# A change to a kernel

A Trainium2 kernel in raw Bass. Each change is traced through the code before it is run; then its result is given, and at the end why.

## The inputs

From the reference program:

~~~python
kernel_name = 'mk_flamingo_gated_d1_seqx_r4_7d5304'
~~~

The reference program's inputs, by name, type and shape:

~~~text
x: float32 [16, 128, 256]
ctx_1024: float32 [16, 128, 256]
g_xattn: float32 [1]
g_ffn: float32 [1]
L0_xattn_Wq: float32 [256, 256]
L0_xattn_Wk: float32 [256, 256]
L0_xattn_Wv: float32 [256, 256]
L0_xattn_Wo: float32 [256, 256]
L0_xattn_bo: float32 [256]
L0_ffn_controller: float32 [256, 32, 4]
L0_ffn_f1: float32 [256, 32, 4, 32]
L0_ffn_bias: float32 [32, 4, 32]
L0_ffn_f2: float32 [32, 4, 32, 256]
~~~

## The kernel

This version passes the check below. Parts that the changes do not touch are left out, as marked.

~~~python
from contextlib import ExitStack
import concourse.bass as bass
from concourse import mybir
F32 = mybir.dt.float32
F32R = mybir.dt.float32r
I32 = mybir.dt.int32
BF16 = mybir.dt.bfloat16
ALU = mybir.AluOpType
ACT = mybir.ActivationFunctionType
AX_X = mybir.AxisListType.X
P = 128
NB = 16
E = 256
KH = E // P
H = 16
D = E // H
HC = 4
NC = H // HC
DP = 32
VP = 3 * D
NE, NS, F = 32, 4, 32
SLOTS = NE * NS
T = 32
NG = P // T
GROUPS = NB * NG
# ... lines 26 to 43 stand in the diff
NEG = -(2.0 ** 100)
def build(nc, x, ctxT, wattn, gbo, ctrl, wexp, constf, out):
    with ExitStack() as ctx, ExitStack() as early:
        def sb(name, shape, dt=F32):
            return ctx.enter_context(nc.sbuf_tensor(name, shape, dt))
        def sb_att(name, shape, dt=F32):
            return early.enter_context(nc.sbuf_tensor(name, shape, dt))
        def sem(name):
            return ctx.enter_context(nc.semaphore(name))
        banks = ctx.enter_context(nc.psum_tensor("banks", [P, 8, 512], F32))
        bank = [banks[:, i, :] for i in range(8)]
        cf = sb("cf", [P, P + HC + P + NG + DP])
        ident = cf[:, 0:P]
        tie = cf[:, P + HC:P + HC + P]
        groupmask = cf[:, P + HC + P:P + HC + P + NG]
# ... lines 59 to 80 left out
        permT = sb("permT", [P, NB, P])
        permb = sb("permb", [P, 2, NG, P], F32R)
        hb = sb("hb", [P, HR, GROUPS])
        ys = sb("ys", [P, 2, NG, E])
        wh = sb_att("wh", [P, 4, KH, E], F32R)
# ... lines 86 to 91 stand in the diff
        onh = sb_att("onh", [P, KH, P], F32R)
        onl = sb_att("onl", [P, KH, P], F32R)
        cTh = sb_att("cTh", [P, CR, 2, KH, P], F32R)
        cTl = sb_att("cTl", [P, CR, 2, KH, P], F32R)
        cT = sb_att("cT", [P, 2, 2, KH, P])
        xTh = sb_att("xTh", [P, 2, KH, P], F32R)
        xTl = sb_att("xTl", [P, 2, KH, P], F32R)
        w = sb_att("w", [P, 4, KH, E])
        qp = sb_att("qp", [P, PARTS, 2 * E], BF16)
        kp = sb_att("kp", [P, PARTS, 2 * E], BF16)
        qr = sb_att("qr", [P, 2 * E])
        kr = sb_att("kr", [P, 2 * E])
        qst = sb_att("qst", [P, STACKS, H, 2, P], BF16)
        kst = sb_att("kst", [P, STACKS, H, 2, P], BF16)
        nmax = sb_att("nmax", [P, 2, H])
        nrest = sb_att("nrest", [P, 2, H])
        npart = sb_att("npart", [P, PARTS, H], BF16)
        nT = sb_att("nT", [PARTS * H, 2, P], BF16)
        early.close()
        wx = sb("wx", [P, NE, KH * P + E + 1])
        routed = sb("routed", [P, KH, SLOTS, GROUPS])
# ... lines 113 to 119 stand in the diff
        ctrl_ready = sem("ctrl_ready")
        gates_loaded = sem("gates_loaded")
        w_loaded = [sem(f"w_loaded{i}") for i in range(4)]
        ctx_loaded = [sem(f"ctx_loaded{i}") for i in range(2)]
        wx_loaded = [sem(f"wx_loaded{i}") for i in range(NE)]
# ... lines 125 to 130 stand in the diff
        act_warm = sem("act_warm")
        stats_ready = sem("stats_ready")
        tanh_ready = sem("tanh_ready")
        bo_ready = sem("bo_ready")
        xn_ready = sem("xn_ready")
# ... lines 136 to 142 left out
        kr_ready = sem("kr_ready")
# ... lines 144 to 146 left out
        k_stacked = [sem(f"k_stacked{i}") for i in range(STACKS)]
        q_done = sem("q_done")
        qh_ready = sem("qh_ready")
        qr_ready = sem("qr_ready")
        qm_ready = sem("qm_ready")
        ql_ready = sem("ql_ready")
        q_kept = sem("q_kept")
        q_stacked = [sem(f"q_stacked{i}") for i in range(STACKS)]
        v_done = sem("v_done")
        v_ready = sem("v_ready")
        s_done = sem("s_done")
        max_ready = sem("max_ready")
        np_step = sem("np_step")
        np_ready = sem("np_ready")
        nT_done = sem("nT_done")
        nT_ready = sem("nT_ready")
        rows_loaded = [sem(f"rows_loaded{i}") for i in range(2)]
# ... lines 164 to 170 left out
        onl_ready = sem("onl_ready")
        y_done = sem("y_done")
        xb_ready = sem("xb_ready")
        x1_ready = sem("x1_ready")
        rn_ready = sem("rn_ready")
# ... lines 176 to 197 left out
        c_done = sem("c_done")
        yo_ready = sem("yo_ready")
        BS, BT, BO, BA, BB = bank[0:2], bank[2:4], bank[4:6], bank[6], bank[7]
        K, Q, V, WO = 0, 1, 2, 3
        block = ctx.enter_context(nc.Block())
# ... lines 203 to 209 stand in the diff
                    sp.wait_ge(c_ready, g - 1)
                sp.dma_start(cT[:, g % 2], ctxT[2 * g:2 * g + 2].rearrange("b p k t -> p b k t"))\
                    .then_inc(ctx_loaded[g % 2], 16)
            def keep_rows(rows, parts, g, mid, low, kept):
                sp.wait_ge(mid, g + 1)
                sp.wait_ge(low, g + 1)
                sp.dma_start(rows[g].rearrange("t r c -> r t c"), parts[:, :, :]).then_inc(kept, 16)
            def stack(st, rows, g, order, kept, stacked):
                sp.wait_ge(kept, 16 * (g + 1))
                if g >= STACKS:
                    sp.wait_ge(t_done, 2 * NC * (g - STACKS + 1))
                at = 0
                for lo, hi in order:
                    n = (hi - lo) * D
# ... lines 224 to 229 stand in the diff
                keep_rows(k_rows, kp, g, km_ready, kl_ready, k_kept)
            def stack_q(g):
                stack(qst, q_rows, g, ((0, 3), (0, 2), (0, 1)), q_kept, q_stacked[g % STACKS])
            def stack_k(g):
# ... lines 234 to 259 stand in the diff
            sp.wait_ge(x1_ready, NB)
            for e in range(NE):
                sp.dma_start(wx[:, e], wexp[e]).then_inc(wx_loaded[e], 16)
            for b in range(NB):
                sp.wait_ge(yo_ready, b + 1)
                sp.dma_start(out[b], xs[:, b, :]).then_inc(stored, 16)
            sp.wait_ge(stored, 16 * NB)
        @block.gpsimd
        def _(pool):
# ... lines 269 to 277 left out
            def context_low(g):
                pool.wait_ge(c_high, g + 1)
                pool.tensor_tensor(cTl[:, g % CR], cT[:, g % 2], cTh[:, g % CR].bitcast(F32), ALU.subtract)\
                    .then_inc(c_ready, 1)
            def low_part(parts, i, rest, mid, g, mid_ready, ready):
                pool.wait_ge(mid_ready, g + 1)
                pool.tensor_tensor(parts[:, i, :], rest[:, :], parts[:, mid, :], ALU.subtract).then_inc(ready, 1)
            def weight_low(m):
                pool.wait_ge(w_high, m + 1)
                pool.tensor_tensor(wl[:, m], w[:, m], wh[:, m].bitcast(F32), ALU.subtract).then_inc(w_low[m], 1)
            def bias_x(b):
                pool.wait_ge(xn_ready, b + 1)
                pool.tensor_tensor(xs[:, b, :], xs[:, b, :], bo_sb[:, :], ALU.add).then_inc(xb_ready, 1)
            def drop_above(n):
                pool.wait_ge(p_ready, n + 1)
# ... lines 293 to 298 stand in the diff
                    pool.wait_ge(y_done, b)
                pool.tensor_tensor(onl[:, :, :], on[:, :, :], onh[:, :, :].bitcast(F32), ALU.subtract)\
                    .then_inc(onl_ready, 1)
            def split_rows(b, k4):
                pool.wait_ge(rh_ready, b + 1)
                pool.tensor_tensor(rl[:, k4], xn[:, k4], rh[:, k4].bitcast(F32), ALU.subtract).then_inc(rl_ready, 1)
# ... lines 305 to 341 stand in the diff
                    split_rows(b + 3, (b + 3) % 4)
        @block.tensor
        def _(pe):
            def transpose_x(g, to):
                pe.wait_ge(xn_ready, 2 * g + 2)
                for b in range(2):
                    for h in range(KH):
                        o = (b * KH + h) * P
                        last = pe.transpose(to[:, o:o + P], xn[:, (2 * g + b) % 4, h * P:(h + 1) * P], ident)
                last.then_inc(xT_done, 1)
            def project(to, m, high, low, o, done=None):
                parts = [(wt[:, m, i, o * P:(o + 1) * P], src[:, :, i, :])
                         for i in range(KH) for wt, src in ((wh, high), (wh, low), (wl, high))]
                for q, (stationary, moving) in enumerate(parts):
# ... lines 356 to 359 left out
            def project_k(g, o, to):
                if o == 0:
                    pe.wait_ge(c_ready, g + 1)
                project(to, K, cTh[:, g % CR], cTl[:, g % CR], o, k_done if o == KH - 1 else None)
            def project_q(g, o, to):
                if o == 0:
                    pe.wait_ge(xTh_ready, g + 1)
                    pe.wait_ge(xTl_ready, g + 1)
                project(to, Q, xTh, xTl, o, q_done if o == KH - 1 else None)
            def project_rows(to, high, low, m, done):
                parts = [(src[:, i, :], wt[:, m, i, :])
                         for i in range(KH) for src, wt in ((high, wh), (high, wl), (low, wh))]
                for q, (stationary, moving) in enumerate(parts):
                    last = pe.matmul(to[:, 0:E], stationary, moving, start=(q == 0), stop=(q == len(parts) - 1))
                last.then_inc(done, 1)
            def project_v(b):
                g = b // 2
                if b == 0:
                    pe.wait_ge(w_low[V], 1)
                pe.wait_ge(nT_ready, b + 1)
                project_rows(BB, cTh[:, g % CR, b % 2], cTl[:, g % CR, b % 2], V, v_done)
# ... lines 381 to 387 stand in the diff
                o, e = (n % NC) // 2, n % 2
                return n // NC, [(4 * e + j) * 2 + o for j in range(HC)]
            def scores(n):
                b, idx = heads(n)
                g = b // 2
                if n % 8 == 0:
                    pe.wait_ge(q_stacked[g % STACKS], 48 * (g // STACKS + 1))
                    pe.wait_ge(k_stacked[g % STACKS], 48 * (g // STACKS + 1))
                if n >= 2:
                    pe.wait_ge(max_ready, n - 1)
                to = BS[n % 2]
                pe.matmul(to[:, :], identb, causal, start=True, stop=False, skip_group_check=True)
                for j, h in enumerate(idx):
                    last = pe.matmul(to[:, j * P:(j + 1) * P], qst[0:SROWS, g % STACKS, h, b % 2, :],
                                     kst[0:SROWS, g % STACKS, h, b % 2, :], start=False, stop=True,
                                     skip_group_check=True)
                last.then_inc(s_done, 1)
            def scores_less_max(n):
# ... lines 406 to 412 stand in the diff
                for j, h in enumerate(idx):
                    last = pe.matmul(to[:, j * P:(j + 1) * P], kst[0:TROWS, g % STACKS, h, b % 2, :],
                                     qst[0:TROWS, g % STACKS, h, b % 2, :], start=True, stop=True)
# ... lines 416 to 423 stand in the diff
                b, (o, e) = n // NC, ((n % NC) // 2, n % 2)
                if n % NC == 0:
                    pe.wait_ge(v_ready, b + 1)
                    if b >= 2:
                        pe.wait_ge(on_ready, b - 1)
# ... lines 429 to 437 left out
            BR, BL, BP = bank[0], bank[1], (bank[2], bank[7])
            BD = ((bank[5], bank[6]), (bank[3], bank[4]))
            def transpose_r(b):
                pe.wait_ge(rn_ready, b + 1)
# ... lines 442 to 448 left out
                for h in range(KH):
                    last = pe.matmul(BL[:, 0:P], ctrl_sb[:, h, :], rT[:, h, :], start=(h == 0), stop=(h == KH - 1))
                last.then_inc(lg_done, 1)
            def spread(b):
                pe.wait_ge(perm_ready, b + 1)
# ... lines 454 to 476 stand in the diff
                    if n == LT:
                        pe.wait_ge(qr_ready, 2)
# ... lines 479 to 510 stand in the diff
            spread(0)
            def route(b):
                k = b % 2
                if b + 2 < NB:
                    logits(b + 2)
                if b + 3 < NB:
                    transpose_r(b + 3)
                if b + 1 < NB:
                    if b == 0:
                        pe.wait_ge(x1_ready, NB)
# ... lines 521 to 525 left out
                for h in range(KH):
                    for q, part in enumerate((rh, rl)):
# ... lines 528 to 532 left out
            def expert_in(e):
# ... lines 534 to 539 left out
                for h in range(KH):
                    for s in range(NS):
                        last = pe.matmul(bank[e % HR][s * F:(s + 1) * F, 0:GROUPS],
# ... lines 543 to 546 left out
            def expert_out(p):
# ... lines 548 to 552 left out
                for e in (2 * p, 2 * p + 1):
                    for h in range(KH):
                        for s in range(NS):
                            o = h * 2 * GROUPS + (e % 2) * GROUPS
                            last = pe.matmul(bank[4 + s][:, o:o + GROUPS],
# ... lines 558 to 570 left out
            BY2, BC = (bank[4:6], bank[6:8]), bank[0:2]
# ... lines 572 to 591 left out
            pe.wait_ge(permT_kept, NB)
            transpose_y(0)
            for b in range(NB):
                if b < NB - 1:
                    transpose_y(b + 1)
# ... lines 597 to 606 stand in the diff
                act.dma_start(w[:, i], wattn[:, i]).then_inc(w_loaded[i], 16)
            act.dma_start(gb[:, :], gbo).then_inc(gates_loaded, 16)
            def context_high(g):
                act.wait_ge(ctx_loaded[g % 2], 16 * (g // 2 + 1))
                if g >= CR:
                    act.wait_ge(v_done, 2 * (g - CR + 1))
                act.activation(cTh[:, g % CR], cT[:, g % 2], ACT.Copy).then_inc(c_high, 1)
            def by_dim(t, m):
                return t[:, m].rearrange("p k (o h d) -> p (k o) d h", o=KH, d=D)
            def weight_high(m):
                act.wait_ge(w_loaded[m], 16)
                if m in (K, Q):
                    for j in range(2 * KH):
                        last = act.activation(wh[:, m].rearrange("p k (o d h) -> p (k o) d h", o=KH, d=D)[:, j],
                                              by_dim(w, m)[:, j], ACT.Copy)
                else:
                    last = act.activation(wh[:, m], w[:, m], ACT.Copy)
                last.then_inc(w_high, 1)
# ... lines 625 to 632 left out
            def k_high(g, of=BA):
                high_part(kp, 2, of, g, k_done, k_kept, kh_ready)
            def q_high(g, of=BA):
                high_part(qp, 0, of, g, q_done, q_kept, qh_ready)
            def k_mid(g):
                mid_part(kp, kr, g, kr_ready, km_ready)
            def q_mid(g):
                mid_part(qp, qr, g, qr_ready, qm_ready)
            def xT_high(g, of=BA):
                act.wait_ge(xT_done, g + 1)
                if g >= 1:
                    act.wait_ge(q_done, g)
                act.activation(xTh[:, :, :, :], of.rearrange("p (b k t) -> p b k t", b=2, k=KH), ACT.Copy)\
                    .then_inc(xTh_ready, 1)
            def keep_v(b):
                act.wait_ge(v_done, b + 1)
                if b == 0:
                    act.wait_ge(ones_ready, 1)
                if b >= VR:
                    act.wait_ge(av_done, NC * (b - VR + 1))
                act.activation(va[:, b % VR, :, D:2 * D], BB[:, 0:E].rearrange("p (h d) -> p h d", h=H), ACT.Copy)\
                    .then_inc(v_ready, 1)
            def exps(n):
                act.wait_ge(t_done, n + 1)
# ... lines 657 to 671 stand in the diff
                    act.wait_ge(y_done, b)
                act.activation(onh[:, :, :], on[:, :, :], ACT.Copy).then_inc(onh_ready, 1)
            def rows_high(b):
                act.wait_ge(rn_ready, b + 1)
                act.activation(rh[:, b % 4], xn[:, b % 4], ACT.Copy).then_inc(rh_ready, 1)
            def keep_r(b):
                act.wait_ge(rT_done, b + 1)
                act.activation(rT[:, :, :], bank[0][:, 0:E].rearrange("p (h t) -> p h t", h=KH), ACT.Copy)\
                    .then_inc(rT_ready, 1)
# ... lines 681 to 733 stand in the diff
                    last = act.activation(routed[:, h, :, b * NG:(b + 1) * NG],
                                          bank[5 - 2 * (b % 2) + h][:, :].rearrange("p (g s) -> p s g", g=NG), ACT.Copy)
                last.then_inc(d_kept, 1)
            for b in range(NB):
                if b + 3 < NB:
                    rows_high(b + 3)
                    keep_r(b + 3)
                keep_d(b, KH if b < NB - 2 else 1)
            def hidden(e):
# ... lines 743 to 745 left out
                act.activation(hb[:, e % HR, :], bank[e % HR][:, 0:GROUPS], ACT.Relu,
# ... lines 747 to 766 left out
        def _(dve):
# ... lines 768 to 771 left out
            def rstd(stage, lo, hi):
                m, q, v, y, t = mv[:, lo:hi, 0], mv[:, lo:hi, 1], ve[:, lo:hi], rs[:, lo:hi], nt[:, lo:hi]
                if stage > 0:
                    dve.wait_ge(dve_step, steps[0])
                if stage == 0:
                    dve.tensor_tensor(m, stats[:, lo:hi, 1], stats[:, lo:hi, 4], ALU.add)
                    dve.tensor_tensor(q, stats[:, lo:hi, 1], stats[:, lo:hi, 4], ALU.subtract)
                    step(dve.tensor_tensor(v, stats[:, lo:hi, 2], stats[:, lo:hi, 5], ALU.add))
                elif stage == 1:
                    dve.tensor_scalar(m, m, 0.5, None, ALU.mult)
                    dve.tensor_scalar(v, v, 1.0 / E, EPS, ALU.mult, ALU.add)
                    step(dve.tensor_tensor(q, q, q, ALU.mult))
                elif stage == 2:
                    step(dve.scalar_tensor_tensor(v, q, 0.25, v, ALU.mult, ALU.add))
                elif stage == 3:
                    dve.tensor_scalar(y.bitcast(I32), v.bitcast(I32), -0.5, RSQRT_SEED, ALU.mult, ALU.add)
                    step(dve.tensor_scalar(q, v, -0.5, None, ALU.mult))
                elif stage % 3 == 1:
                    step(dve.tensor_tensor(t, q, y, ALU.mult))
                elif stage % 3 == 2:
                    step(dve.tensor_tensor(t, t, y, ALU.mult))
                else:
                    step(dve.scalar_tensor_tensor(y, t, 1.5, y, ALU.add, ALU.mult))
            def rstd_ready():
# ... lines 796 to 812 stand in the diff
            def normalize_x(b):
                if b >= 4:
                    dve.wait_ge(xT_done, (b - 4) // 2 + 1)
                normalize(b, xn_ready)
            def weight_low(m):
                dve.wait_ge(w_high, m + 1)
                for j in range(2 * KH):
                    by_dim = [t[:, m].rearrange("p k (o d h) -> p (k o) d h", o=KH, d=D)[:, j] for t in (wl, wh)]
                    last = dve.tensor_tensor(by_dim[0], w[:, m].rearrange("p k (o h d) -> p (k o) d h", o=KH, d=D)[:, j],
                                             by_dim[1].bitcast(F32), ALU.subtract)
                last.then_inc(w_low[m], 1)
            def k_rest(g, of=BA):
                dve.wait_ge(kh_ready, g + 1)
                if g >= 1:
                    dve.wait_ge(kl_ready, g)
                dve.tensor_tensor(kr[:, :], of, kp[:, 2, :], ALU.subtract).then_inc(kr_ready, 1)
            def q_rest(g, of=BA):
                dve.wait_ge(qh_ready, g + 1)
                if g >= 1:
                    dve.wait_ge(ql_ready, g)
                dve.tensor_tensor(qr[:, :], of, qp[:, 0, :], ALU.subtract).then_inc(qr_ready, 1)
            def xT_low(g, of=BA):
                dve.wait_ge(xTh_ready, g + 1)
                dve.tensor_tensor(xTl[:, :, :, :], of.rearrange("p (b k t) -> p b k t", b=2, k=KH),
                                  xTh[:, :, :, :].bitcast(F32), ALU.subtract).then_inc(xTl_ready, 1)
            def row_max(n):
                b, o, e = n // NC, (n % NC) // 2, n % 2
                dve.wait_ge(s_done, n + 1)
# ... lines 841 to 858 stand in the diff
                    .then_inc(rsum_ready, 1)
                dve.wait_ge(rsum_ready, b + 1)
                if b >= 1:
                    dve.wait_ge(onl_ready, b)
                dve.tensor_tensor(on[:, :, :], BO[b % 2][:, 0:E].rearrange("p (h t) -> p h t", h=KH), rsum[:, :, :],
                                  ALU.mult).then_inc(on_ready, 1)
            def residual(b):
                dve.wait_ge(y_done, b + 1)
                dve.wait_ge(xb_ready, b + 1)
                dve.scalar_tensor_tensor(xs[:, b, :], BB[:, 0:E], tg[:, 0:1], xs[:, b, :], ALU.mult, ALU.add)\
                    .then_inc(x1_ready, 1)
                dve.wait_ge(x1_ready, b + 1)
                dve.bn_stats(stats[:, b, :], xs[:, b, :]).then_inc(stats_ready, 1)
            lg = lt[:, :].rearrange("p (g t) -> p g t", g=NG)
            def add_ramp(b):
# ... lines 874 to 876 left out
                dve.tensor_tensor(lt[:, :], bank[1][:, 0:P], tie, ALU.add).then_inc(lt_ready, 1)
            def pick(b):
# ... lines 879 to 884 left out
                dve.tensor_tensor(pc[:, b % 2, :].rearrange("p (g t) -> p g t", g=NG), lg,
                                  gmax[:, :, None].to_broadcast([P, NG, T]), ALU.is_equal).then_inc(perm_ready, 1)
            def spread(b):
                dve.wait_ge(pm_done, b + 1)
                if b >= 2:
# ... lines 890 to 952 stand in the diff
            dve.wait_ge(stats_ready, NB)
            def route(b):
                stages = range(4 * b, min(4 * b + 4, RSTD_STAGES))
                if b == 4:
                    rstd_ready()
                for stage in stages[:2]:
                    rstd(stage, late, NB)
                if b + 2 < NB:
                    add_ramp(b + 2)
                if b + 4 < NB:
                    dve.wait_ge(rl_ready, b + 1)
                    normalize(b + 4, rn_ready)
                for stage in stages[2:]:
                    rstd(stage, late, NB)
# ... lines 967 to 972 left out
            for b in range(NB - 2, NB):
                dve.wait_ge(d_done, b + 1)
                dve.tensor_copy(routed[:, 1, :, b * NG:(b + 1) * NG],
                                bank[6 - 2 * (b % 2)][:, :].rearrange("p (g s) -> p s g", g=NG))\
                    .then_inc(d_kept_dve, 1)
            def hidden(e):
# ... lines 979 to 981 left out
                dve.tensor_scalar(hb[:, e % HR, :], bank[e % HR][:, 0:GROUPS], wx[:, e, KH * P + E:],
# ... lines 983 to 993 left out
            for b in range(NB):
                dve.wait_ge(c_done, b + 1)
                dve.scalar_tensor_tensor(xs[:, b, :], bank[b % 2][:, 0:E], tg[:, 1:2], xs[:, b, :], ALU.mult, ALU.add)\
# ... lines 997 to 1007 left out
def kernel(**inputs):
# ... lines 1009 to 1015 left out
    wo = a["L0_xattn_Wo"].T.reshape(KH, NC // KH, HC, D, E).transpose(0, 2, 1, 3, 4).reshape(E, E)
    f1 = a["L0_ffn_f1"].reshape(KH, P, NE, NS * F).transpose(2, 1, 0, 3).reshape(NE, P, KH * NS * F)
    f2 = a["L0_ffn_f2"].reshape(NE, NS * F, E)
    laid = {
# ... lines 1020 to 1025 left out
        "constf": constants(),
# ... lines 1027 to 1037 left out
~~~

## The check

Each version is built for the chip and then run in the instruction-level simulator with its race detector on. The run must end, and the outputs must be finite and agree with the reference within bounds. A version can fail by a data race, a semaphore race, a deadlock, NaN or inf, wrong values, a read of memory that it has not written, or a refusal by the build. The simulator fills memory that was never written with NaN and refuses most reads of bytes that still belong to an earlier tile.

## Change 1, to the kernel above

~~~diff
--- before.py
+++ after.py
@@ -26,18 +26,18 @@
 HR = 4
 NG2 = NB // 2
 CH = NB * NC
-LT = 6
-LA = 8
-SLOTS_N = 4 * NB + 12
+LT = 8
+LA = 10
+SLOTS_N = 4 * NB + 17
 PARTS = 3
+XL = ((0, 2), (2, 4), (4, 8), (8, 16))
 SROWS = 6 * D
 TROWS = SROWS + PARTS
-STACKS = 3
+STACKS = 4
 CR = 4
 VR = 3
 PR = 4
 PAIRS = NE // 2
-XC = 4
 RSTD_STAGES = 13
 EPS = 1e-5
 RSQRT_SEED = float(0x5F3759DF)
@@ -86,6 +86,7 @@
         wl = sb_att("wl", [P, 4, KH, E], F32R)
         va = sb_att("va", [P, VR, H, VP])
         ones = sb_att("ones", [P, VP])
+        shift = sb_att("shift", [PARTS, 2 * P], BF16)
         pT = sb_att("pT", [P, PR, HC * P])
         rsum = sb_att("rsum", [P, KH, P])
         on = sb_att("on", [P, KH, P])
@@ -113,7 +114,7 @@
         by_set = routed[:, :, :, :].rearrange("p h (s e) g -> p s h (e g)", s=NS)
         q_rows = nc.dram_tensor("q_rows", (NG2, PARTS, P, 2 * E), BF16).ap()
         k_rows = nc.dram_tensor("k_rows", (NG2, PARTS, P, 2 * E), BF16).ap()
-        x_loaded = [sem(f"x_loaded{i}") for i in range(NB // XC)]
+        x_loaded = [sem(f"x_loaded{i}") for i in range(len(XL))]
         consts_loaded = sem("consts_loaded")
         masks_ready = sem("masks_ready")
         small_loaded = sem("small_loaded")
@@ -125,6 +126,7 @@
         stored = sem("stored")
         ones_ready = sem("ones_ready")
         shift_ready = sem("shift_ready")
+        shift_stacked = sem("shift_stacked")
         w_high = sem("w_high")
         w_low = [sem(f"w_low{i}") for i in range(4)]
         dve_step = sem("dve_step")
@@ -203,7 +205,7 @@
         @block.sync
         def _(sp):
             def load_x(i):
-                lo, hi = i * XC, (i + 1) * XC
+                lo, hi = XL[i]
                 sp.dma_start(xs[:, lo:hi, :], x[lo:hi].rearrange("b s e -> s b e")).then_inc(x_loaded[i], 16)
             def load_context(g):
                 if g >= 2:
@@ -224,6 +226,10 @@
                     sp.dma_start(st[at:at + n, g % STACKS].rearrange("p h b c -> p (h b c)"),
                                  rows[g, lo:hi].rearrange("t (d h) c -> (t d) (h c)", d=D)).then_inc(stacked, 16)
                     at += n
+            def place_max(b):
+                sp.wait_ge(nT_ready, b + 1)
+                sp.dma_start(qst[SROWS:TROWS, (b // 2) % STACKS, :, b % 2, :], nT[:, b % 2, :])\
+                    .then_inc(rows_loaded[b % 2], 16)
             def keep_q(g):
                 keep_rows(q_rows, qp, g, qm_ready, ql_ready, q_kept)
             def keep_k(g):
@@ -234,26 +240,35 @@
                 stack(kst, k_rows, g, ((0, 3), (1, 3), (2, 3)), k_kept, k_stacked[g % STACKS])
             load_x(0)
             load_context(0)
+            sp.wait_ge(shift_ready, 1)
+            sp.dma_start(kst[SROWS:TROWS].rearrange("p s h b c -> p (s h) (b c)"),
+                         shift[:, None, :].to_broadcast([PARTS, STACKS * H, 2 * P])).then_inc(shift_stacked, 16)
+            load_x(1)
             load_context(1)
-            for i in range(1, NB // XC):
-                load_x(i)
+            load_x(2)
+            keep_q(0)
+            keep_k(0)
+            stack_q(0)
+            stack_k(0)
+            load_x(3)
+            load_context(2)
+            keep_q(1)
+            keep_k(1)
+            stack_q(1)
+            stack_k(1)
+            load_context(3)
             sp.dma_start(ctrl_in[:, :, :], ctrl).then_inc(small_loaded, 16)
-            keep_k(0)
-            stack_k(0)
-            load_context(2)
-            keep_q(0)
-            stack_q(0)
-            load_context(3)
-            keep_k(1)
-            keep_q(1)
-            stack_k(1)
-            stack_q(1)
-            for g in range(NG2):
+            for g in range(NG2 + 1):
+                if g >= 1:
+                    place_max(2 * g - 1)
                 if 1 <= g < NG2 - 1:
                     keep_q(g + 1)
                     stack_q(g + 1)
                 if g + 2 < NG2:
                     keep_k(g + 2)
+                if g < NG2:
+                    place_max(2 * g)
+                if g + 2 < NG2:
                     stack_k(g + 2)
                 if g + 4 < NG2:
                     load_context(g + 4)
@@ -293,6 +308,18 @@
                 p = pT[:, n % PR, :].rearrange("p (j q) -> p j q", j=HC)
                 pool.affine_select(p, p, [[0, HC], [1, P]], ALU.is_ge, 0.0, base=0, channel_multiplier=-1)\
                     .then_inc(pz_ready, 1)
+            def split_max(b):
+                m, r = nmax[:, b % 2, :], nrest[:, b % 2, :]
+                pool.wait_ge(max_ready, NC * (b + 1))
+                if b >= 1:
+                    pool.wait_ge(nT_done, b)
+                pool.tensor_copy(npart[:, 0, :], m).then_inc(np_step, 1)
+                pool.wait_ge(np_step, 3 * b + 1)
+                pool.tensor_tensor(r, m, npart[:, 0, :], ALU.subtract).then_inc(np_step, 1)
+                pool.wait_ge(np_step, 3 * b + 2)
+                pool.tensor_copy(npart[:, 1, :], r).then_inc(np_step, 1)
+                pool.wait_ge(np_step, 3 * b + 3)
+                pool.tensor_tensor(npart[:, 2, :], r, npart[:, 1, :], ALU.subtract).then_inc(np_ready, 1)
             def split_out(b):
                 pool.wait_ge(onh_ready, b + 1)
                 if b >= 1:
@@ -305,37 +332,40 @@
             def keep_perm(b, k):
                 pool.wait_ge(perm_ready, b + 1)
                 pool.tensor_copy(permT[:, b, :], pc[:, k, :]).then_inc(permT_kept, 1)
-            context_low(0)
             pool.wait_ge(consts_loaded, 16)
             pool.tensor_copy(identb, ident).then_inc(masks_ready, 1)
+            context_low(0)
+            low_part(qp, 2, qr, 1, 0, qm_ready, ql_ready)
             low_part(kp, 0, kr, 1, 0, km_ready, kl_ready)
             context_low(1)
-            low_part(qp, 2, qr, 1, 0, qm_ready, ql_ready)
+            low_part(qp, 2, qr, 1, 1, qm_ready, ql_ready)
             low_part(kp, 0, kr, 1, 1, km_ready, kl_ready)
-            low_part(qp, 2, qr, 1, 1, qm_ready, ql_ready)
+            context_low(2)
             weight_low(V)
-            context_low(2)
-            weight_low(WO)
             pool.wait_ge(small_loaded, 16)
             pool.tensor_copy(ctrl_sb[:, :, :].rearrange("p h (s e) -> p h s e", s=NS),
                              ctrl_in[:, :, :].rearrange("p h (e s) -> p h s e", s=NS)).then_inc(ctrl_ready, 1)
-            pool.wait_ge(bo_ready, 1)
+            weight_low(WO)
             for n in range(SLOTS_N):
                 s, g = n % 8, n // 8
+                if s % 4 == 0 and 0 <= n // 4 - 1 < NB:
+                    split_max(n // 4 - 1)
                 if 0 <= n - LT < CH:
                     drop_above(n - LT)
-                if s % 4 == 1 and 0 <= n // 4 - 3 < NB:
-                    split_out(n // 4 - 3)
+                if s % 4 == 0 and 0 <= n // 4 - 4 < NB:
+                    split_out(n // 4 - 4)
                 if s == 1 and 2 <= g + 1 < NG2:
                     low_part(qp, 2, qr, 1, g + 1, qm_ready, ql_ready)
-                if s == 5 and g + 2 < NG2:
+                if s == 3 and g + 2 < NG2:
                     low_part(kp, 0, kr, 1, g + 2, km_ready, kl_ready)
                 if s % 4 == 2 and n // 4 < NB:
+                    if n == 2:
+                        pool.wait_ge(bo_ready, 1)
                     bias_x(n // 4)
-                if s == 7 and g + 3 < NG2:
+                if s == 5 and g + 3 < NG2:
                     context_low(g + 3)
-                if LT + CH <= n < LT + CH + 3:
-                    split_rows(n - LT - CH, n - LT - CH)
+                if n in (CH + 7, CH + 9, CH + 11):
+                    split_rows((n - CH - 7) // 2, (n - CH - 7) // 2)
             for b in range(NB):
                 keep_perm(b, b % 2)
                 if b + 3 < NB:
@@ -381,7 +411,9 @@
             def project_out(b):
                 if b == 0:
                     pe.wait_ge(w_low[WO], 1)
-                pe.wait_ge(v_ready, min(b + 3, NB))
+                pe.wait_ge(v_ready, min(b + 4, NB))
+                if b >= 1:
+                    pe.wait_ge(x1_ready, b)
                 pe.wait_ge(onl_ready, b + 1)
                 project_rows(BB, onh, onl, WO, y_done)
             def heads(n):
@@ -406,7 +438,7 @@
                 b, idx = heads(n)
                 g = b // 2
                 if n % NC == 0:
-                    pe.wait_ge(rows_loaded[b % 2], 48 * (b // 2 + 1))
+                    pe.wait_ge(rows_loaded[b % 2], 16 * (b // 2 + 1))
                 if n >= 2:
                     pe.wait_ge(p_ready, n - 1)
                 to = BT[n % 2]
@@ -416,8 +448,10 @@
                 last.then_inc(t_done, 1)
             def spread_max(b):
                 pe.wait_ge(np_ready, b + 1)
-                if b >= 3:
-                    pe.wait_ge(x1_ready, b - 2)
+                if b >= 1:
+                    pe.wait_ge(v_ready, b)
+                if b >= 4:
+                    pe.wait_ge(x1_ready, b - 3)
                 pe.matmul(BB[0:PARTS * H, 0:P], npart[:, :, :].rearrange("p t h -> p (t h)"), identb,
                           start=True, stop=True).then_inc(nT_done, 1)
             def weigh_v(n):
@@ -454,23 +488,22 @@
                 if b >= 2:
                     pe.wait_ge(pm_ready, b - 1)
                 pe.transpose(BP[b % 2][:, 0:P], pc[:, b % 2, :], ident).then_inc(pm_done, 1)
+            pe.wait_ge(consts_loaded, 16)
+            transpose_x(0, BB)
             pe.wait_ge(w_low[K], 1)
             for o in range(KH):
                 project_k(0, o, BA)
-            pe.wait_ge(consts_loaded, 16)
-            transpose_x(0, BB)
             pe.wait_ge(w_low[Q], 1)
             for o in range(KH):
                 project_q(0, o, bank[4])
+            transpose_x(1, bank[3])
             for o in range(KH):
                 project_k(1, o, bank[5])
-            transpose_x(1, bank[3])
             for o in range(KH):
                 project_q(1, o, bank[2])
             pe.wait_ge(masks_ready, 3)
             pe.wait_ge(ones_ready, 2)
-            pe.wait_ge(shift_ready, 1)
-            pe.wait_ge(ctrl_ready, 1)
+            pe.wait_ge(shift_stacked, 16)
             for n in range(SLOTS_N):
                 s, g = n % 8, n // 8
                 if 0 <= n - LT < CH:
@@ -479,32 +512,37 @@
                     scores_less_max(n - LT)
                 if n < CH:
                     scores(n)
-                if s % 4 == 0 and 0 <= n // 4 - 1 < NB:
-                    if n == 4:
+                if s % 4 == 1 and 0 <= n // 4 - 1 < NB:
+                    if n == 5:
                         pe.wait_ge(xTl_ready, 1)
                     spread_max(n // 4 - 1)
                 if 0 <= n - LA < CH:
                     weigh_v(n - LA)
-                if s in (1, 2) and g + 2 < NG2:
-                    if s == 1 and g >= 1:
-                        pe.wait_ge(qr_ready, g + 2)
-                    project_k(g + 2, s - 1, BA)
-                if s % 4 == 0 and 0 <= n // 4 - 1 < NB:
+                if s == 0 and g + 2 < NG2:
+                    if n == 0:
+                        pe.wait_ge(kr_ready, 1)
+                        project_k(g + 2, 0, BA)
+                    project_k(g + 2, 1, BA)
+                if s % 4 == 2 and 0 <= n // 4 - 1 < NB:
                     project_v(n // 4 - 1)
-                if s == 4 and g + 2 < NG2:
+                if s == 2 and g + 2 < NG2:
                     pe.wait_ge(kr_ready, g + 3)
                     transpose_x(g + 2, BA)
-                if s % 4 == 2 and 0 <= (n - 14) // 4 < NB:
-                    project_out((n - 14) // 4)
-                if s in (6, 7) and g + 2 < NG2:
-                    project_q(g + 2, s - 6, BA)
-                if n == CH + 1:
+                if s in (4, 5) and g + 2 < NG2:
+                    project_q(g + 2, s - 4, BA)
+                if s % 4 == 3 and 0 <= (n - 19) // 4 < NB:
+                    project_out((n - 19) // 4)
+                if s == 7 and g + 3 < NG2:
+                    pe.wait_ge(qr_ready, g + 3)
+                    project_k(g + 3, 0, BA)
+                if n == CH + 5:
                     pe.wait_ge(max_ready, CH)
+                    pe.wait_ge(ctrl_ready, 1)
                     transpose_r(0)
-                if n == CH + 3:
+                if n == CH + 7:
                     logits(0)
                     transpose_r(1)
-                if n == CH + 5:
+                if n == CH + 9:
                     logits(1)
                     transpose_r(2)
             pe.wait_ge(p_ready, CH)
@@ -597,10 +635,9 @@
                 combine(b)
         @block.scalar
         def _(act):
+            act.dma_start(cf[:, :], constf).then_inc(consts_loaded, 16)
             for i in range(2):
                 act.dma_start(w[:, i], wattn[:, i]).then_inc(w_loaded[i], 16)
-                if i == 0:
-                    act.dma_start(cf[:, :], constf).then_inc(consts_loaded, 16)
             act.wait_ge(act_warm, 1)
             act.activation(warm[:, :], warm[:, :], ACT.Exp)
             for i in range(2, 4):
@@ -657,15 +694,11 @@
                 if n >= PR:
                     act.wait_ge(av_done, n - PR + 1)
                 act.activation(pT[:, n % PR, :], BT[n % 2], ACT.Exp, scale=float(D) ** -0.5).then_inc(p_ready, 1)
-            def place_max(b):
+            def keep_max(b):
                 act.wait_ge(nT_done, b + 1)
                 if b >= 2:
-                    act.wait_ge(rows_loaded[b % 2], 48 * (b // 2))
+                    act.wait_ge(rows_loaded[b % 2], 16 * (b // 2))
                 act.activation(nT[:, b % 2, :], BB[0:PARTS * H, 0:P], ACT.Copy).then_inc(nT_ready, 1)
-                act.wait_ge(nT_ready, b + 1)
-                for t in range(PARTS):
-                    act.dma_start(qst[SROWS + t:SROWS + t + 1, (b // 2) % STACKS, :, b % 2, :], nT[t * H:(t + 1) * H, b % 2, :])\
-                        .then_inc(rows_loaded[b % 2], 16)
             def out_high(b):
                 act.wait_ge(on_ready, b + 1)
                 if b >= 1:
@@ -681,53 +714,47 @@
             context_high(0)
             weight_high(K)
             weight_high(Q)
+            xT_high(0, BB)
             k_high(0)
+            q_high(0, bank[4])
+            q_mid(0)
+            k_mid(0)
             context_high(1)
-            k_mid(0)
-            xT_high(0, BB)
-            q_high(0, bank[4])
+            xT_high(1, bank[3])
             k_high(1, bank[5])
-            q_mid(0)
-            k_mid(1)
-            xT_high(1, bank[3])
-            weight_high(V)
             q_high(1, bank[2])
             q_mid(1)
+            k_mid(1)
+            context_high(2)
+            weight_high(V)
             act.wait_ge(gates_loaded, 16)
             act.activation(tg[:, :], gates_sb[:, :], ACT.Tanh).then_inc(tanh_ready, 1)
-            context_high(2)
             weight_high(WO)
             for n in range(SLOTS_N):
                 s, g = n % 8, n // 8
-                if s == 5 and g + 2 < NG2:
+                if s == 3 and g + 2 < NG2:
                     xT_high(g + 2)
-                if s % 4 == 1 and 0 <= n // 4 - 3 < NB:
+                if s % 4 == 3 and 0 <= n // 4 - 1 < NB:
+                    keep_v(n // 4 - 1)
+                if s % 4 == 3 and 0 <= n // 4 - 3 < NB:
                     out_high(n // 4 - 3)
                 if 0 <= n - LT < CH:
                     exps(n - LT)
-                if s % 4 == 0 and 0 <= n // 4 - 1 < NB:
-                    place_max(n // 4 - 1)
                 if s % 4 == 1 and 0 <= n // 4 - 1 < NB:
-                    keep_v(n // 4 - 1)
-                if s == 0 and 2 <= g + 1 < NG2:
-                    q_high(g + 1)
-                if s == 1 and 2 <= g + 1 < NG2:
-                    q_mid(g + 1)
-                if s == 3 and g + 2 < NG2:
+                    keep_max(n // 4 - 1)
+                if s == 1 and g + 2 < NG2:
                     k_high(g + 2)
-                if s == 4 and g + 2 < NG2:
+                if s == 2 and g + 2 < NG2:
                     k_mid(g + 2)
-                if s == 6 and g + 3 < NG2:
+                if s == 4 and g + 3 < NG2:
                     context_high(g + 3)
-                if n == CH + 2:
-                    rows_high(0)
-                    keep_r(0)
-                if n == CH + 4:
-                    rows_high(1)
-                    keep_r(1)
-                if n == CH + 6:
-                    rows_high(2)
-                    keep_r(2)
+                if s == 6 and g + 2 < NG2:
+                    q_high(g + 2)
+                if s == 7 and g + 2 < NG2:
+                    q_mid(g + 2)
+                if n in (CH + 6, CH + 8, CH + 10):
+                    rows_high((n - CH - 6) // 2)
+                    keep_r((n - CH - 6) // 2)
             def keep_d(b, halves=KH):
                 act.wait_ge(d_done, b + 1)
                 for h in range(halves):
@@ -796,17 +823,19 @@
                 dve.wait_ge(dve_step, steps[0])
             def statistics(lo, hi):
                 for b in range(lo, hi):
-                    if b == lo or b % XC == 0:
-                        dve.wait_ge(x_loaded[b // XC], 16)
+                    for i, (first, end) in enumerate(XL):
+                        if b == first or b == lo and first < b < end:
+                            dve.wait_ge(x_loaded[i], 16)
                     last = dve.bn_stats(stats[:, b, :], xs[:, b, :])
                 step(last)
             dve.memset(warm[:, :], 0.0).then_inc(act_warm, 1)
-            statistics(0, XC)
-            rstd_ready()
-            for stage in range(RSTD_STAGES):
-                rstd(stage, 0, XC)
-            rstd_ready()
-            dve.memset(kst[SROWS:TROWS], 1.0).then_inc(shift_ready, 1)
+            dve.memset(shift[:, :], 1.0).then_inc(shift_ready, 1)
+            def rstd_rows(lo, hi):
+                statistics(lo, hi)
+                rstd_ready()
+                for stage in range(RSTD_STAGES):
+                    rstd(stage, lo, hi)
+                rstd_ready()
             def normalize(b, ready):
                 dve.tensor_scalar(xn[:, b % 4, :], xs[:, b, :], mv[:, b, 0:1], rs[:, b:b + 1],
                                   ALU.subtract, ALU.mult).then_inc(ready, 1)
@@ -841,18 +870,6 @@
                 dve.tensor_reduce(nmax[:, b % 2, :].rearrange("p (e j o) -> p e o j", e=2, o=KH)[:, e, o],
                                   BS[n % 2].rearrange("p (j t) -> p j t", j=HC), AX_X, ALU.max, negate=True)\
                     .then_inc(max_ready, 1)
-            def split_max(b):
-                m, r = nmax[:, b % 2, :], nrest[:, b % 2, :]
-                dve.wait_ge(max_ready, NC * (b + 1))
-                if b >= 1:
-                    dve.wait_ge(nT_done, b)
-                dve.tensor_copy(npart[:, 0, :], m).then_inc(np_step, 1)
-                dve.wait_ge(np_step, 3 * b + 1)
-                dve.tensor_tensor(r, m, npart[:, 0, :], ALU.subtract).then_inc(np_step, 1)
-                dve.wait_ge(np_step, 3 * b + 2)
-                dve.tensor_copy(npart[:, 1, :], r).then_inc(np_step, 1)
-                dve.wait_ge(np_step, 3 * b + 3)
-                dve.tensor_tensor(npart[:, 2, :], r, npart[:, 1, :], ALU.subtract).then_inc(np_ready, 1)
             def weigh_out(b):
                 dve.wait_ge(av_done, NC * (b + 1))
                 dve.reciprocal(rsum[:, :, :], BO[b % 2][:, E:2 * E].rearrange("p (h t) -> p h t", h=KH))\
@@ -890,63 +907,68 @@
                     dve.wait_ge(d_done, b - 1)
                 dve.tensor_tensor(permb[:, b % 2, :, :], bank[(2, 7)[b % 2]][:, None, 0:P].to_broadcast([P, NG, P]),
                                   groupmask[:, :, None].to_broadcast([P, NG, P]), ALU.mult).then_inc(pm_ready, 1)
+            rstd_rows(0, 2)
             normalize_x(0)
             normalize_x(1)
             weight_low(K)
             weight_low(Q)
+            xT_low(0, BB)
             k_rest(0)
-            xT_low(0, BB)
+            q_rest(0, bank[4])
+            rstd_rows(2, 4)
             normalize_x(2)
             normalize_x(3)
-            q_rest(0, bank[4])
+            xT_low(1, bank[3])
             k_rest(1, bank[5])
-            xT_low(1, bank[3])
             q_rest(1, bank[2])
+            rstd_rows(4, 8)
             dve.wait_ge(gates_loaded, 16)
             dve.wait_ge(tanh_ready, 1)
             dve.tensor_scalar(bo_sb[:, :], bo_sb[:, :], tg[:, 0:1], None, ALU.mult).then_inc(bo_ready, 1)
-            statistics(XC, NB)
-            for stage in range(RSTD_STAGES):
-                if stage == 0:
-                    rstd_ready()
-                rstd(stage, XC, NB)
-            rstd_ready()
             late = 12
             for n in range(SLOTS_N):
                 s, g = n % 8, n // 8
+                if s % 4 == 0 and 0 <= (n - 20) // 4 < NB:
+                    residual((n - 20) // 4)
                 if n < CH:
                     row_max(n)
-                if s % 4 == 3 and n // 4 < NB:
-                    split_max(n // 4)
-                if s % 4 == 3 and 0 <= (n - 15) // 4 < NB:
-                    residual((n - 15) // 4)
-                if s == 0 and 2 <= g + 1 < NG2:
-                    q_rest(g + 1)
-                if s % 4 == 0 and 0 <= n // 4 - 3 < NB:
+                if s in (0, 1) and g + 2 < NG2:
+                    normalize_x(2 * (g + 2) + s)
+                if s == 1 and g + 2 < NG2:
+                    k_rest(g + 2)
+                if s == 3 and g + 2 < NG2:
+                    xT_low(g + 2)
+                if s == 6 and g + 2 < NG2:
+                    q_rest(g + 2)
+                if s % 4 == 2 and 0 <= n // 4 - 3 < NB:
                     weigh_out(n // 4 - 3)
-                if s in (1, 2) and g + 2 < NG2:
-                    normalize_x(2 * (g + 2) + s - 1)
-                if s == 3 and g + 2 < NG2:
-                    k_rest(g + 2)
-                if s == 5 and g + 2 < NG2:
-                    xT_low(g + 2)
-                if n == CH - 2:
+                if 4 <= n < 8:
+                    statistics(8 + 2 * (n - 4), 10 + 2 * (n - 4))
+                    if n == 7:
+                        rstd_ready()
+                if 8 <= n < 15:
+                    for stage in range(2 * (n - 8), min(2 * (n - 8) + 2, RSTD_STAGES)):
+                        rstd(stage, 8, NB)
+                    if n == 14:
+                        rstd_ready()
+                if n == CH:
                     dve.wait_ge(stats_ready, late)
-                if CH - 2 <= n < CH + 2:
-                    for stage in range(4 * (n - CH + 2), min(4 * (n - CH + 2) + 4, RSTD_STAGES)):
+                if CH <= n < CH + 4:
+                    for stage in range(4 * (n - CH), min(4 * (n - CH) + 4, RSTD_STAGES)):
                         rstd(stage, 0, late)
-                if n == CH + 2:
+                if n == CH + 4:
                     rstd_ready()
                     normalize(0, rn_ready)
-                if n == CH + 3:
+                if n == CH + 6:
                     normalize(1, rn_ready)
-                if n == CH + 4:
+                if n == CH + 7:
+                    normalize(2, rn_ready)
+                if n == CH + 8:
                     add_ramp(0)
-                    normalize(2, rn_ready)
                     pick(0)
-                if n == CH + 5:
+                if n == CH + 9:
                     normalize(3, rn_ready)
-                if n == CH + 6:
+                if n == CH + 10:
                     add_ramp(1)
                     pick(1)
             spread(0)
~~~

### Trace

1. Hunks in order.
- Constants: LT 8, LA 10, SLOTS_N 81, STACKS 4, x chunks from `XL`.
- New `shift` buffer and `shift_stacked`; one `x_loaded` per `XL` entry.
- SP: `load_x`, new `place_max` (`nT` to `qst[SROWS:TROWS]`, `rows_loaded` +16), shift DMA to `kst`, reordered prologue and loop.
- Pool: gains `split_max` (`nmax`, `nrest`, `npart`), reordered prologue and slots.
- PE: guards on `BB` in `project_out` and `spread_max`, a count of 16 for `rows_loaded`, moved projections through `BA`, later `transpose_r`.
- ACT: constants loaded first, `keep_max` without DMAs, reordered slots.
- DVE: `split_max` removed, statistics in four pieces, memset of `shift`, reordered slots.

2. Space. `STACKS = 4` adds 8192 B to each of `qst` and `kst`, and `shift` adds 512 B. The printed early buffers then sum to 148,000 B: weights `wh`, `wl`, `w` 24,576; `va`, `ones`, `shift` 9,920; `pT` 8,192; `rsum`, `on`, `onh`, `onl` 4,096; the context and x buffers 24,576; `qp`, `kp`, `qr`, `kr` 10,240; stacks 65,536; the max buffers 864. `wx` plus `routed` is about 131,200 B, so the early side sets the peak. Printed persistent buffers (`cf`, `permT`, `permb`, `hb`, `ys`) add 22,688 B. The declarations of `xs`, `xn`, `rh`, `rl` and others are left out; at their evident shapes they bring it to about 205,000 to 209,000 B, against the roughly 208 KiB (212,992 B) which the Trainium skill's SBUF page calls usable. The full total cannot be formed, so this stays a risk.

3. The ones rows. `dve.memset(shift...)` increments `shift_ready`; SP waits 1, then copies [3, 64, 256] to [3, 64, 256] over all four stacks. PE waits `shift_stacked` 16 before slot 0. Stack DMAs write partitions 0..95 and this writes 96..98. Disjoint; closed.

4. `place_max`. The destination is [3, 16, 128], the source [48, 128], both 6144 elements in the order t, h, c, which matches `"p t h -> p (t h)"`. Is it legal? The Trainium skill's DMA page warns about non-leading dims that step partitions; as written, each side steps partitions only in dim 0. The old copy already paired [1, 16, 128] with [16, 128]. Whether the builder accepts the wider mismatch is not shown by the code. Counts: one DMA gives 16, PE waits `16 * (b // 2 + 1)`, and `keep_max(b)` waits `16 * (b // 2)` before reusing `nT`. For b=2 that is 16, from b=0. Correct.

5. `nmax` now crosses engines. `row_max` for b+2 overwrites slot b%2 with only the `s_done` wait. Can Pool still be reading? `scores(4b+8)` follows `spread_max(b)` (slot 4b+5) on PE, which waits `np_ready >= b+1`; that is incremented after `np_step` covered the reads of `m`. So `s_done` carries the order. `npart` is guarded by `nT_done >= b`. The same-engine steps wait on `np_step` 3b+1, 3b+2, 3b+3. All operands are SBUF, legal for Pool.

6. `BB`, by PE slot: `spread_max(b)` at 4b+5, `project_v(b)` at 4b+6, `project_out(b)` at 4b+19. Before `spread_max(b)` come `project_v(b-1)` (`v_ready >= b`) and `project_out(b-4)` at 4b+3 (`x1_ready >= b-3`). `project_v` waits `nT_ready >= b+1`. `project_out(b)` follows `project_v(b+3)`, and waits `v_ready >= b+4`. In the tail the minimum holds 16, and `x1_ready >= b` guards successive outputs. Last: b=15 at slot 79, residual at slot 80, inside 81. The first transpose in `BB` is guarded by `xTl_ready` 1 at n=5.

7. `BA`. Slot 0 waits `kr_ready` 1 and projects K of group 2. Then slot 8g+2 waits `kr_ready >= g+3` for the transpose, slot 8g+4 waits `xTh_ready` and `xTl_ready` for the projections at 8g+4 and 5, and slot 8g+7 waits `qr_ready >= g+3` before `project_k(g+3, 0)`. Each DVE reader itself waits for the ACT reader. The other half comes at 8(g+1). Group 7's halves come at g=4, s=7 and g=5, s=0. Banks 2..5 are freed by `qr_ready` 2 at n=8.

8. Does the prologue close a cycle? ACT's `k_high(1)` may wait for `k_kept`, hence SP's `keep_k(0)`, behind `keep_q(0)`. Those need `q_mid(0)`, `k_mid(0)`, both earlier on ACT, and Pool's two low parts, issued before `context_low(1)`. `load_context(2)` needs `c_ready` 1, and `context_high(2)` comes later. PE's `transpose_x(1)` needs `xn_ready` 4, which DVE reaches after `q_rest(0)`, whose projection precedes it on PE. No cycle.

9. Steady cycles. `keep_max(b)` on ACT at 4b+5 needs PE 4b+5, Pool 4b+4, ACT 4b+3 and DVE 4b+4. `out_high(b)` at 4b+15 needs `project_out(b-1)` in the same slot; that needs `v_ready` b+3 from `keep_v(b+2)`, placed just before it on ACT. Within a slot PE issues `scores_less_max` before ACT's `exps` needs it. SP at loop g waits up to keep_max slot 8g+5 and serves PE at 8g+8; `place_max(2g-1)` serves 8g+4 from slot 8g+1. Loop g=8 places b=15. `stack_k(g)` waits `t_done` of slot 8g-17 and serves 8g. No wait points to a later slot.

10. Context and x. `context_high(g+3)` at 8g+4 needs `v_done` 2g, from PE 8g+2. `normalize_x(4)` at slot 0 uses rows 4..7 finished by `rstd_rows(4, 8)`; row 8 at slot 16 uses stages finished at n=14. Statistics of 8..15 run at slots 4..7 and wait `x_loaded[3]`; `bias_x(8)` waits `xn_ready` 9, so they read raw x.

11. Tail. `residual(11)` is at slot 64, just before `stats_ready` 12 is waited for. Thirteen stages fill 64..67, and `normalize(0)` is at 68. `transpose_r(0)` at 69, `keep_r(0)` 70, `logits(0)` 71, `add_ramp(0)` 72, `logits(1)` 73, `add_ramp(1)` 74. `split_rows` at 71, 73, 75 follows `rows_high` at 70, 72, 74. `ctrl_ready` is waited for at 69 before the logits. Order holds.

12. Weighing. No race, cycle or count fault appears. The riskiest new access is Pool's read of `nmax` against the later `row_max`, closed by `pe.wait_ge(np_ready, b + 1)` ahead of the scores. Remaining doubts are the `place_max` shapes and unseen allocations, both build matters. The forecast is a pass.

Verdict before the run: it passes the check (chance of passing: 80 in 100).

### Result

The version passed the check. It also gave the right result on a Trainium2 chip.

## Why change 1 passed

A near version failed with a data race:

~~~text
PsumBankConflict: PSUM bank conflict (core 0): PE WRITE(banks) and the earlier DVE READ(banks) both use PSUM bank 7, partitions 0-31, and nothing orders them: the earlier instruction is DVE instruction #292 and engine PE is only synchronized with DVE instructions through #288.
[cut]
~~~

From that version to this one:

~~~diff
--- before.py
+++ after.py
@@ -413,4 +413,6 @@
                     pe.wait_ge(w_low[WO], 1)
                 pe.wait_ge(v_ready, min(b + 4, NB))
+                if b >= 1:
+                    pe.wait_ge(x1_ready, b)
                 pe.wait_ge(onl_ready, b + 1)
                 project_rows(BB, onh, onl, WO, y_done)
~~~

The easiest place to break was bank 7 (`BB`) in the drain. `residual(b)` reads it on DVE, and PE's next `project_out` overwrites it. Earlier, `spread_max(b + 3)` stands between `project_out(b - 1)` and `project_out(b)`, and its `pe.wait_ge(x1_ready, b - 3)`, in its own index, demands x1_ready >= b. `spread_max` ends at block 15, so from `project_out(13)` it protects nothing. `v_ready` is capped at 16 and carries no news of `residual`.

For b=15, PE writes at slot 79 and `residual(14)` reads at slot 76. The wait `onl_ready` 16 reaches back only to `weigh_out(15)` at slot 74, ahead of that read in the DVE queue. The added `pe.wait_ge(x1_ready, b)` requires 15 and so covers it.

Without that line the near version reported PE WRITE against DVE READ on bank 7, ordered only through #288, with the read at #292. Likely pair: `project_out(15)` and `residual(14)`; the gap of four fits `add_ramp(1)`, two instructions of the partly printed `pick(1)`, then the read. The message does not name the pair.

The deciding rule is in the message and on the Trainium skill's PSUM page: two engines on one bank and quadrant must be ordered. The passing version was right on the chip; the near version on a chip: not run.

The trace in hindsight. The forecast was right. Step 6 decided it: "In the tail the minimum holds 16, and `x1_ready >= b` guards successive outputs". It names the line the near version lacked, though not that `spread_max` stops at block 15, and step 12 ranked `nmax` as riskier. Recounted: 148,000, 131,200 and 22,688 B, and slots 79 and 80, all hold. Step 2's range of 205,000 to 209,000 B rested on left-out declarations, and step 4 left the `place_max` shapes to the builder; the pass settles both doubts.

To carry over. When a PSUM bank is shared by several PE writers and one writer's wait stands in for another's, follow the last loop trips, where that writer has stopped, and check that the remaining writer itself waits for the last reader of the bank.
